# Slot schedule for splitting the last context chunk in the key/value projection loop

A Trainium2 kernel in raw Bass, reviewed for correctness before it was run.

## The reference

~~~python
import numpy as np
import jax
import jax.numpy as jnp
def _softmax(x, axis=-1):
    return jax.nn.softmax(x, axis=axis)
def _gelu(x):
    return jax.nn.gelu(x, approximate=True)
def _silu(x):
    return jax.nn.silu(x)
def _sigmoid(x):
    return jax.nn.sigmoid(x)
def _layernorm(x, axis=-1, eps=1e-05):
    m = jnp.mean(x, axis=axis, keepdims=True)
    v = jnp.var(x, axis=axis, keepdims=True)
    return (x - m) / jnp.sqrt(v + eps)
def _scatter_add(tgt, idx, src, axis=0):
    return tgt.at[idx].add(src)
def _segment_sum(src, seg, n):
    return jax.ops.segment_sum(src, seg, n)
kernel_name = 'mk_perceiver_d1_seqx_r2_62171c'
def setup_inputs(seed: int=0):
    np.random.seed(seed)
    _w = jnp.asarray
    def _rec_inputs():
        import jax
        import jax.numpy as jnp
        _rk = jax.random.key(seed)
        x = -0.0002928 + 1 * jax.random.normal(jax.random.fold_in(_rk, 1), (1, 512, 512), jnp.float32)
        _lenS = 512 - jax.random.randint(jax.random.fold_in(_rk, 7), (1,), 0, max(1, 512 // 4) + 1, jnp.int32)
        _lenS2 = 8192 - jax.random.randint(jax.random.fold_in(_rk, 8), (1,), 0, max(1, 8192 // 4) + 1, jnp.int32)
        _ctx_1024P = jax.random.normal(jax.random.fold_in(_rk, 11), (1, 16, 512), jnp.float32)
        _ctx_1024c = jax.random.dirichlet(jax.random.fold_in(_rk, 511), 0.3 * jnp.ones((16,), jnp.float32), (1, 8192))
        _ctx_1024t = jnp.einsum('bsk,bkd->bsd', _ctx_1024c, _ctx_1024P)
        _ctx_1024t = _ctx_1024t * jax.lax.rsqrt(jnp.mean(jnp.square(_ctx_1024t)) + 1e-12) * 0.953939
        ctx_1024 = 4.13588e-05 + 0.999923 * (_ctx_1024t + 0.3 * jax.random.normal(jax.random.fold_in(_rk, 611), (1, 8192, 512), jnp.float32))
        itok_BxS_0_4095 = jax.random.randint(jax.random.fold_in(_rk, 12), (1, 512), 0, 2048, jnp.int32)
        itok_BxS2_1_4095 = jax.random.randint(jax.random.fold_in(_rk, 13), (1, 8192), 1, 2048, jnp.int32)
        return (x, ctx_1024, itok_BxS_0_4095, itok_BxS2_1_4095)
    x, ctx_1024, itok_BxS_0_4095, itok_BxS2_1_4095 = _rec_inputs()
    def _L0_xattn_setup():
        import jax, jax.numpy as jnp
        import numpy as np
        N_EMBED = 512
        N_HEAD = 16
        HEAD_DIM = N_EMBED // N_HEAD
        ROPE_BASE = 10000.0
        def rotate_half(x):
            x1, x2 = jnp.split(x, 2, axis=-1)
            return jnp.concatenate((-x2, x1), axis=-1)
        def rope_cos_sin(position_ids):
            inv_freq = 1.0 / ROPE_BASE ** (jnp.arange(0, HEAD_DIM, 2, dtype=jnp.float32) / HEAD_DIM)
            freqs = position_ids.astype(jnp.float32)[:, :, None] * inv_freq[None, None, :]
            emb = jnp.concatenate((freqs, freqs), axis=-1)
            return (jnp.cos(emb), jnp.sin(emb))
        def apply_rope(x, cos, sin):
            cos = cos[:, None, :, :]
            sin = sin[:, None, :, :]
            return x * cos + rotate_half(x) * sin
        key = jax.random.key(seed)
        ks = jax.random.split(key, 10)
        B, Tx, Ty = (4, 512, 1024)
        x = jax.random.normal(ks[0], (B, Tx, N_EMBED), dtype=jnp.float32)
        y = jax.random.normal(ks[1], (B, Ty, N_EMBED), dtype=jnp.float32)
        x_pos = jnp.sort(jax.random.randint(ks[2], (B, Tx), 0, 2048), axis=-1)
        y_pos = jnp.sort(jax.random.randint(ks[3], (B, Ty), 0, 2048), axis=-1)
        s = 1.0 / np.sqrt(N_EMBED)
        W_q = jax.random.normal(ks[4], (N_EMBED, N_EMBED), dtype=jnp.float32) * s
        b_q = jnp.zeros((N_EMBED,), dtype=jnp.float32)
        W_kv = jax.random.normal(ks[5], (N_EMBED, 2 * N_EMBED), dtype=jnp.float32) * s
        b_kv = jnp.zeros((2 * N_EMBED,), dtype=jnp.float32)
        W_o = jax.random.normal(ks[6], (N_EMBED, N_EMBED), dtype=jnp.float32) * s
        b_o = jnp.zeros((N_EMBED,), dtype=jnp.float32)
        return {'x': x, 'y': y, 'W_q': W_q, 'b_q': b_q, 'W_kv': W_kv, 'b_kv': b_kv, 'W_o': W_o, 'b_o': b_o, 'x_pos': x_pos, 'y_pos': y_pos}
    _L0_xattn_all = _L0_xattn_setup()
    _L0_xattn_in = {k: v for k, v in _L0_xattn_all.items() if k in ('W_q', 'b_q', 'W_kv', 'b_kv', 'W_o', 'b_o')}
    del _L0_xattn_all
    def _L0_attn_setup():
        import jax, jax.numpy as jnp
        import numpy as np
        import math
        RIEMANN_ZEROS_IM = (14.134725142, 21.022039639, 25.01085758, 30.424876126, 32.935061588, 37.586178159, 40.918719012, 43.327073281, 48.005150881, 49.773832478, 52.970321478, 56.446247697, 59.347044003, 60.831778525, 65.112544048, 67.079810529, 69.546401711, 72.067157674, 75.704690699, 77.144840069, 79.33737502, 82.910380854, 84.735492981, 87.425274613, 88.809111208, 92.491899271, 94.651344041, 95.870634228, 98.831194218, 101.317851006, 103.72553804, 105.446623052)
        D_MODEL = 512
        N_HEADS = 16
        D_HEAD = D_MODEL // N_HEADS
        N_PAIRS = D_HEAD // 2
        _gamma = np.asarray(RIEMANN_ZEROS_IM[:N_PAIRS], dtype=np.float32)
        INV_FREQ = jnp.asarray(1.0 / (_gamma / _gamma[0]))
        def _rotate(x, cos, sin):
            x1 = x[..., 0::2]
            x2 = x[..., 1::2]
            rx1 = x1 * cos - x2 * sin
            rx2 = x1 * sin + x2 * cos
            return jnp.stack([rx1, rx2], axis=-1).reshape(x.shape)
        key = jax.random.key(seed)
        k1, k2, k3 = jax.random.split(key, 3)
        b, n = (4, 1024)
        x = jax.random.normal(k1, (b, n, D_MODEL), dtype=jnp.float32)
        w_qkv = jax.random.normal(k2, (D_MODEL, 3 * D_MODEL), dtype=jnp.float32) / math.sqrt(D_MODEL)
        w_o = jax.random.normal(k3, (D_MODEL, D_MODEL), dtype=jnp.float32) / math.sqrt(D_MODEL)
        log_scale = jnp.zeros((N_HEADS,), dtype=jnp.float32)
        return {'x': x, 'w_qkv': w_qkv, 'w_o': w_o, 'log_scale': log_scale}
    _L0_attn_all = _L0_attn_setup()
    _L0_attn_in = {k: v for k, v in _L0_attn_all.items() if k in ('w_qkv', 'w_o', 'log_scale')}
    del _L0_attn_all
    def _L0_ffn_setup():
        import jax, jax.numpy as jnp
        import numpy as np
        TOPK = 4
        key = jax.random.key(seed)
        ks = jax.random.split(key, 9)
        B, T, D = (4, 1024, 512)
        E, H = (32, 128)
        HS = H * TOPK
        s = lambda k, shape, fan: jax.random.normal(k, shape, dtype=jnp.float32) / np.sqrt(fan)
        return {'x': jax.random.normal(ks[0], (B, T, D), dtype=jnp.float32), 'router_w': s(ks[1], (E, D), D), 'router_bias': jnp.zeros((E,), dtype=jnp.float32), 'gate_w': s(ks[2], (E, H, D), D), 'up_w': s(ks[3], (E, H, D), D), 'down_w': s(ks[4], (E, D, H), H), 'sgate_w': s(ks[5], (HS, D), D), 'sup_w': s(ks[6], (HS, D), D), 'sdown_w': s(ks[7], (D, HS), HS)}
    _L0_ffn_all = _L0_ffn_setup()
    _L0_ffn_in = {k: v for k, v in _L0_ffn_all.items() if k in ('router_w', 'router_bias', 'gate_w', 'up_w', 'down_w', 'sgate_w', 'sup_w', 'sdown_w')}
    del _L0_ffn_all
    return {'x': x, 'ctx_1024': ctx_1024, 'itok_BxS_0_4095': itok_BxS_0_4095, 'itok_BxS2_1_4095': itok_BxS2_1_4095, 'L0_xattn_W_q': _L0_xattn_in['W_q'], 'L0_xattn_b_q': _L0_xattn_in['b_q'], 'L0_xattn_W_kv': _L0_xattn_in['W_kv'], 'L0_xattn_b_kv': _L0_xattn_in['b_kv'], 'L0_xattn_W_o': _L0_xattn_in['W_o'], 'L0_xattn_b_o': _L0_xattn_in['b_o'], 'L0_attn_w_qkv': _L0_attn_in['w_qkv'], 'L0_attn_w_o': _L0_attn_in['w_o'], 'L0_attn_log_scale': _L0_attn_in['log_scale'], 'L0_ffn_router_w': _L0_ffn_in['router_w'], 'L0_ffn_router_bias': _L0_ffn_in['router_bias'], 'L0_ffn_gate_w': _L0_ffn_in['gate_w'], 'L0_ffn_up_w': _L0_ffn_in['up_w'], 'L0_ffn_down_w': _L0_ffn_in['down_w'], 'L0_ffn_sgate_w': _L0_ffn_in['sgate_w'], 'L0_ffn_sup_w': _L0_ffn_in['sup_w'], 'L0_ffn_sdown_w': _L0_ffn_in['sdown_w']}
def reference(x, ctx_1024, itok_BxS_0_4095, itok_BxS2_1_4095, L0_xattn_W_q, L0_xattn_b_q, L0_xattn_W_kv, L0_xattn_b_kv, L0_xattn_W_o, L0_xattn_b_o, L0_attn_w_qkv, L0_attn_w_o, L0_attn_log_scale, L0_ffn_router_w, L0_ffn_router_bias, L0_ffn_gate_w, L0_ffn_up_w, L0_ffn_down_w, L0_ffn_sgate_w, L0_ffn_sup_w, L0_ffn_sdown_w):
    import jax
    import jax.numpy as jnp
    def _L0_xattn_ref(x, y, W_q, b_q, W_kv, b_kv, W_o, b_o, x_pos, y_pos):
        import jax, jax.numpy as jnp
        import numpy as np
        N_EMBED = 512
        N_HEAD = 16
        HEAD_DIM = N_EMBED // N_HEAD
        ROPE_BASE = 10000.0
        def rotate_half(x):
            x1, x2 = jnp.split(x, 2, axis=-1)
            return jnp.concatenate((-x2, x1), axis=-1)
        def rope_cos_sin(position_ids):
            inv_freq = 1.0 / ROPE_BASE ** (jnp.arange(0, HEAD_DIM, 2, dtype=jnp.float32) / HEAD_DIM)
            freqs = position_ids.astype(jnp.float32)[:, :, None] * inv_freq[None, None, :]
            emb = jnp.concatenate((freqs, freqs), axis=-1)
            return (jnp.cos(emb), jnp.sin(emb))
        def apply_rope(x, cos, sin):
            cos = cos[:, None, :, :]
            sin = sin[:, None, :, :]
            return x * cos + rotate_half(x) * sin
        B, Tx, C = x.shape
        Ty = y.shape[1]
        q = x @ W_q + b_q
        kv = y @ W_kv + b_kv
        k, v = jnp.split(kv, 2, axis=-1)
        q = q.reshape(B, Tx, N_HEAD, HEAD_DIM).transpose(0, 2, 1, 3)
        k = k.reshape(B, Ty, N_HEAD, HEAD_DIM).transpose(0, 2, 1, 3)
        v = v.reshape(B, Ty, N_HEAD, HEAD_DIM).transpose(0, 2, 1, 3)
        cos_q, sin_q = rope_cos_sin(x_pos)
        cos_k, sin_k = rope_cos_sin(y_pos)
        q = apply_rope(q, cos_q, sin_q)
        k = apply_rope(k, cos_k, sin_k)
        scale = 1.0 / np.sqrt(HEAD_DIM)
        scores = jnp.einsum('bhqd,bhkd->bhqk', q, k) * scale
        attn = jax.nn.softmax(scores, axis=-1)
        out = jnp.einsum('bhqk,bhkd->bhqd', attn, v)
        out = out.transpose(0, 2, 1, 3).reshape(B, Tx, C)
        return out @ W_o + b_o
    def _L0_attn_ref(x, w_qkv, w_o, log_scale):
        import jax, jax.numpy as jnp
        import numpy as np
        import math
        RIEMANN_ZEROS_IM = (14.134725142, 21.022039639, 25.01085758, 30.424876126, 32.935061588, 37.586178159, 40.918719012, 43.327073281, 48.005150881, 49.773832478, 52.970321478, 56.446247697, 59.347044003, 60.831778525, 65.112544048, 67.079810529, 69.546401711, 72.067157674, 75.704690699, 77.144840069, 79.33737502, 82.910380854, 84.735492981, 87.425274613, 88.809111208, 92.491899271, 94.651344041, 95.870634228, 98.831194218, 101.317851006, 103.72553804, 105.446623052)
        D_MODEL = 512
        N_HEADS = 16
        D_HEAD = D_MODEL // N_HEADS
        N_PAIRS = D_HEAD // 2
        _gamma = np.asarray(RIEMANN_ZEROS_IM[:N_PAIRS], dtype=np.float32)
        INV_FREQ = jnp.asarray(1.0 / (_gamma / _gamma[0]))
        def _rotate(x, cos, sin):
            x1 = x[..., 0::2]
            x2 = x[..., 1::2]
            rx1 = x1 * cos - x2 * sin
            rx2 = x1 * sin + x2 * cos
            return jnp.stack([rx1, rx2], axis=-1).reshape(x.shape)
        b, n, d = x.shape
        qkv = (x @ w_qkv).reshape(b, n, 3, N_HEADS, D_HEAD)
        q, k, v = (qkv[:, :, 0], qkv[:, :, 1], qkv[:, :, 2])
        q = q.transpose(0, 2, 1, 3)
        k = k.transpose(0, 2, 1, 3)
        v = v.transpose(0, 2, 1, 3)
        scale = jnp.exp(log_scale)
        pos = jnp.arange(n, dtype=jnp.float32)
        theta = pos[None, None, :, None] * INV_FREQ[None, None, None, :] * scale[None, :, None, None]
        cos, sin = (jnp.cos(theta), jnp.sin(theta))
        q = _rotate(q, cos, sin)
        k = _rotate(k, cos, sin)
        scores = jnp.einsum('bhqd,bhkd->bhqk', q, k) / math.sqrt(D_HEAD)
        causal = jnp.tril(jnp.ones((n, n), dtype=bool))
        scores = jnp.where(causal[None, None], scores, -jnp.inf)
        attn = jax.nn.softmax(scores, axis=-1)
        out = jnp.einsum('bhqk,bhkd->bhqd', attn, v)
        out = out.transpose(0, 2, 1, 3).reshape(b, n, d)
        return out @ w_o
    def _L0_ffn_ref(x, router_w, router_bias, gate_w, up_w, down_w, sgate_w, sup_w, sdown_w):
        import jax, jax.numpy as jnp
        import numpy as np
        TOPK = 4
        B, T, D = x.shape
        flat = x.reshape(B * T, D)
        logits = flat.astype(jnp.float32) @ router_w.T + router_bias
        scores = jax.nn.softmax(logits, axis=-1)
        topk_scores, topk_idx = jax.lax.top_k(scores, TOPK)
        topk_scores = topk_scores / jnp.clip(topk_scores.sum(axis=-1, keepdims=True), 1e-12, None)
        h = jax.nn.silu(jnp.einsum('nd,ehd->neh', flat, gate_w)) * jnp.einsum('nd,ehd->neh', flat, up_w)
        expert_out = jnp.einsum('neh,edh->ned', h, down_w)
        sel = jnp.take_along_axis(expert_out, topk_idx[:, :, None], axis=1)
        out = (sel * topk_scores.astype(flat.dtype)[:, :, None]).sum(axis=1)
        out = out + jax.nn.silu(flat @ sgate_w.T) * (flat @ sup_w.T) @ sdown_w.T
        return out.reshape(B, T, D)
    x = x + _L0_xattn_ref(_layernorm(x, axis=-1), ctx_1024, L0_xattn_W_q, L0_xattn_b_q, L0_xattn_W_kv, L0_xattn_b_kv, L0_xattn_W_o, L0_xattn_b_o, itok_BxS_0_4095, itok_BxS2_1_4095)
    x = x + _L0_attn_ref(_layernorm(x, axis=-1), L0_attn_w_qkv, L0_attn_w_o, L0_attn_log_scale)
    x = x + _L0_ffn_ref(_layernorm(x, axis=-1), L0_ffn_router_w, L0_ffn_router_bias, L0_ffn_gate_w, L0_ffn_up_w, L0_ffn_down_w, L0_ffn_sgate_w, L0_ffn_sup_w, L0_ffn_sdown_w)
    return x
_drawn_inputs = setup_inputs
def setup_inputs(seed=0):
    import zlib
    import numpy as np
    out = dict(_drawn_inputs(seed))
    spreads = {'L0_xattn_b_q': (0.0, 0.419),
     'L0_xattn_b_kv': (0.0, 0.1),
     'L0_xattn_b_o': (0.0, 0.1),
     'L0_attn_log_scale': (0.0, 0.1),
     'L0_ffn_router_bias': (0.0, 0.1)}
    factors = {}
    for name, (base, spread) in spreads.items():
        noise = np.random.default_rng([zlib.crc32(name.encode()), seed]).standard_normal(out[name].shape)
        drawn = base * np.exp(spread * noise) if base else spread * noise
        out[name] = jnp.asarray(drawn.astype(out[name].dtype))
    for name, factor in factors.items():
        out[name] = (out[name] * factor).astype(out[name].dtype)
    return out
~~~

## The kernel before

This version failed with a data race:

~~~text
RaceCondition: Single-core race (core 0)
WRITE(R1) without proper synchronization with prior op READ(R1) which is Pool instruction #242, but this WRITE is only synchronized with Pool instructions through #239.
Prior Instruction I-6949 :  PL TensorTensor wait:S[act_done]>=478 out=[dt.float32r@R3_set:[[2048, 128], [1, 2048]]] in=[dt.float32@y0_set:[[2048, 128], [1, 2048]], dt.float32@R1_set:[[2048, 128], [1, 2048]]] op=AluOpType.subtract  update:S[pool_done]++1
Current Instruction I-6951 : ACT TensorCopy out=[dt.float32r@R1_set+1536:[[2048, 128], [1, 512]]] in=[dt.float32@y0_set+1536:[[2048, 128], [1, 512]]]  update:S[act_done]++1
~~~

Parts that the change does not touch are left out, as marked.

~~~python
import math
from contextlib import ExitStack
import concourse.bass as bass
from concourse import mybir
F32 = mybir.dt.float32
F32R = mybir.dt.float32r
I32 = mybir.dt.int32
ALU = mybir.AluOpType
ACT = mybir.ActivationFunctionType
AX = mybir.AxisListType.X
T = 512
D = 512
NKEY = 8192
NCH = 16
NE = 36
SCALE = 1.0 / math.sqrt(32.0)
EPS = 1e-5
MAGIC = 12582912.0
INV2PI = 0.15915494309189535
P2A = 6.28125
P2B = 0.0019350051879882812
P2C = 3.019915981956753e-07
HALF_PI = 1.5707963267948966
NEG = -1.0e30
class Engine:
# ... lines 26 to 42 left out
    def last(self):
        return (self.sem, self.n) if self.n else None
class Lane:
    def __init__(self, sem):
        self.sem, self.n = sem, 0
    def dma(self, q, out, in_):
        out, in_ = (a.bitcast(F32) if a.dtype == F32R else a for a in (out, in_))
        q.e.dma_start(out, in_).then_inc(self.sem, 16)
        self.n += 16
        return (self.sem, self.n)
def build(nc, A, out):
    top = ExitStack()
    with top:
        def sem(name):
            return top.enter_context(nc.semaphore(name))
        PE = Engine(nc.tensor, sem("pe_done"))
        DV = Engine(nc.vector, sem("dve_done"))
        AC = Engine(nc.scalar, sem("act_done"))
        PL = Engine(nc.gpsimd, sem("pool_done"))
        SP = Engine(nc.sync, sem("sp_done"))
# ... lines 63 to 66 left out
        def stack():
            st = ExitStack()
            def sb(name, shape, dt=F32):
                return st.enter_context(nc.sbuf_tensor(name, shape, dt))
# ... lines 71 to 89 left out
        kscr = nc.dram_tensor("kscr", (4, NCH, 2, 128, 512), F32, kind="Internal").ap()
        vscr = nc.dram_tensor("vscr", (4, NCH, 128, 512), F32, kind="Internal").ap()
        cscr = nc.dram_tensor("cscr", (8, 2, 2, 16, 2, 512), F32, kind="Internal").ap()
        qscr = nc.dram_tensor("qscr", (4, 128, 4, 512), F32, kind="Internal").ap()
        wscr = nc.dram_tensor("wscr", (NE, 512), F32, kind="Internal").ap()
        PS = top.enter_context(nc.psum_tensor("PS", [128, 8, 512], F32))
# ... lines 96 to 99 left out
        X = sbp("X", [128, 4, 512])
# ... lines 101 to 151 left out
        R = [sbc(f"R{i}", [128, 4, 512], F32R) for i in range(4)]
# ... lines 153 to 230 left out
        for hf in range(2):
            for s in range(2):
                for t, src in ((0, cosv), (1, nn if s == 0 else sinv)):
                    t_cscr = l_t[hf].dma(SP, cscr[:, hf, s, :, t, :], src[:, hf * 512:(hf + 1) * 512])
        t_cscr = [(l.sem, l.n) for l in l_t]
# ... lines 236 to 290 left out
        l_ko = lane("l_ko")
        l_lo = lane("l_lo")
        l_vo = lane("l_vo")
        yin, yhm, ylm, csm = {}, {}, {}, {}
        k_use, kh_out, kl_out, v_out, khm, khd_m, kl_m = {}, {}, {}, {}, {}, {}, {}
        kev, ropes = {}, {}
        halves = [(i + 16) % 32 for i in range(32)]
        maxfree, cycle, half = [None] * 3, [0], {}
        bank = [0, [None, None]]
        slot, events = [0], {}
        def at_slot(n, fn, *a_):
            events.setdefault(n, []).append((fn, a_))
        def tick():
            for fn, a_ in events.pop(slot[0], []):
                fn(*a_)
            slot[0] += 1
        def load_y(c):
            if c < NCH:
                SP.wait(yhm.get(c - 1), ylm.get(c - 1))
                yin[c] = load_input(c)
        def load_cs(c):
            if c < NCH:
                SP.wait(ropes.get((c - 2, 3)))
                for r in range(0, 128, 32):
                    csm[c] = l_cs[c % 2].dma(SP, cs[c % 2][r:r + 32, :, :],
                                             cscr[c // 2, c % 2].rearrange("s f t n -> (s f) t n"))
        def y_high(c, k):
            AC.wait(yin[c], k_use.get(c - 2))
            yhm[c] = AC.sig(nc.scalar.copy(yh[c % 2][:, k, :], y[0][:, k, :]))
        def y_low(c):
            PL.wait(yin[c], k_use.get(c - 2), yhm[c])
            ylm[c] = PL.sig(nc.gpsimd.tensor_tensor(yl[c % 2][:, :, :], y[0][:, :, :], yh[c % 2][:, :, :].bitcast(F32),
                                                    ALU.subtract))
            load_y(c + 1)
        def rope(c, g):
            x, z, ct = kr[c % 2][:, g, :], ks[:, g, :], cs[c % 2]
            DV.wait(kev[c][g], t_wqs, ropes.get((c - 1, g)))
            m = DV.sig(nc.vector.stream_shuffle(z, x, halves))
            E = PL if c else DV
            E.wait(m, csm[c])
            a = E.sig(E.e.tensor_tensor(x, x, ct[:, 0, :], ALU.mult))
            b_ = E.sig(E.e.tensor_tensor(z, z, ct[:, 1, :], ALU.mult))
            E.wait(a, b_)
            ropes[c, g] = E.sig(E.e.tensor_tensor(x, x, z, ALU.add))
            E.wait(ropes[c, g], max_last.get(c - 2))
            khd_m[c, g] = E.sig(E.e.tensor_tensor(khd[c % 2][:, g, 512:768], x[:, 0:256], x[:, 256:512], ALU.subtract))
            if g == 3:
                load_cs(c + 2)
        def key_high(c, g):
            x_ = khd[c % 2]
            AC.wait(ropes[c, g], max_last.get(c - 2), kh_out.get(c - 2))
            khm[c, g] = AC.sig(nc.scalar.copy(x_[:, g, 0:512], kr[c % 2][:, g, :]))
        def key_low(c):
            PL.wait(khm[c, 3], kl_out.get(c - 1), k_use[-1])
            kl_m[c] = PL.sig(nc.gpsimd.tensor_tensor(kl[:, :, :], kr[c % 2][:, :, :], kh[c % 2][:, :, :].bitcast(F32),
                                                     ALU.subtract))
            SP.wait(khm[c, 3])
            kh_out[c] = l_ko.dma(SP, kscr[:, c, 0].rearrange("g p n -> p g n"), kh[c % 2][:, :, :])
            SP.wait(kl_m[c])
            kl_out[c] = l_lo.dma(SP, kscr[:, c, 1].rearrange("g p n -> p g n"), kl[:, :, :])
        def score_pairs(c, g, qp, which, left, right):
            for t in range(2):
                qt = 2 * qp + t
                for hd in range(4):
                    rows = slice(32 * hd, 32 * hd + 32)
                    keys = slice(256, 512) if hd // 2 == which else slice(512, 768)
                    o = PS[:, 2 * (left if hd // 2 == which else right) + hd % 2, t * 256:(t + 1) * 256]
                    ins = nc.tensor.matmul(o, qh[rows, g, qt * 128:(qt + 1) * 128], khd[c % 2][rows, g, keys],
                                           start=True, stop=True)
            return PE.sig(ins)
        def relu(i, b, m):
            AC.wait(m)
            return AC.sig(nc.scalar.activation(rel[i][:, :, :, :],
                                               PS[:, 2 * b:2 * b + 2, :].rearrange("p j (t n) -> p j t n", t=2), ACT.Relu))
        def larger(c, g, qp, hp, i, b, *marks):
            DV.wait(*marks)
            for j in range(2):
                for t in range(2):
                    m = DV.sig(nc.vector.tensor_tensor_reduce(
                        out=rel[i][:, j, t, :], in0=PS[:, 2 * b + j, t * 256:(t + 1) * 256], in1=rel[i][:, j, t, :],
                        scale=1.0, scalar=NEG, op0=ALU.add, op1=ALU.max,
                        accum_out=mpart[:, 4 * (2 * hp + j) + g, 2 * qp + t, c:c + 1]))
            return m
        def maxima_1(c, i):
            g, qp = i // 2, i % 2
            r = [(cycle[0] + j) % 3 for j in range(3)]
            PE.wait(qhm[g], khm[c, g], khd_m[c, g], maxfree[r[0]], maxfree[r[1]])
            m = score_pairs(c, g, qp, 0, r[0], r[1])
            half[c, i] = r, relu(0, r[1], m)
        def maxima_2(c, i):
            g, qp = i // 2, i % 2
            r, t_r = half.pop((c, i))
            cycle[0] += 1
            PE.wait(maxfree[r[2]], t_r)
            max_last[c] = m = score_pairs(c, g, qp, 1, r[1], r[2])
            maxfree[r[2]] = t_l = relu(1, r[2], m)
            maxfree[r[1]] = larger(c, g, qp, 1, 0, r[1], m, t_r)
            maxfree[r[0]] = larger(c, g, qp, 0, 1, r[0], t_l)
        angle_steps, trig, wave = [], [None] * 4, {}
        def load_positions():
            SP.wait(t_cscr, list(qrot.values()))
            wave["pos"] = l_a.dma(SP, cosv[:, 0:512], A["c_pos"].to_broadcast([128, 512]))
        def first_angle():
            DV.wait(wave["pos"], t_ex)
            wave["pr"] = DV.sig(nc.vector.tensor_scalar(cosv[:, 512:1024], cosv[:, 0:512], cst[:, 2:3], None, ALU.mult))
        def angle_step(g, k):
            a, n_ = cs2[:, 1, g, :], cs2[:, 0, g, :]
            DV.wait(trig[g] if k else wave["pr"])
            if k == 0:
                ins = nc.vector.tensor_scalar(a, cosv[:, 512:1024], ex[:, g:g + 1], None, ALU.mult)
            elif k == 1:
                ins = nc.vector.tensor_scalar(n_, a, INV2PI, MAGIC, ALU.mult, ALU.add)
            elif k == 2:
                ins = nc.vector.tensor_scalar(n_, n_, MAGIC, None, ALU.subtract)
            elif k < 6:
                ins = nc.vector.scalar_tensor_tensor(a, n_, -(P2A, P2B, P2C)[k - 3], a, ALU.mult, ALU.add)
            else:
                ins = nc.vector.tensor_scalar(a, a, 3.1415925, -3.1415925, ALU.min, ALU.max)
            trig[g] = DV.sig(ins)
        def wave_step(g, k):
            a, n_ = cs2[:, 1, g, :], cs2[:, 0, g, :]
            AC.wait(wave[g, k - 1] if k else trig[g])
            if k == 0:
                ins = nc.scalar.activation(n_, a, ACT.Abs)
            elif k == 1:
                ins = nc.scalar.activation(a, a, ACT.Sin, scale=cst[:, 20:21])
            else:
                ins = nc.scalar.activation(n_, n_, ACT.Sin, scale=-1.0, bias=hpi[:, 0:1])
            wave[g, k] = AC.sig(ins)
        max_last = {}
        kp = [kh[0], kl, kh[1]]
        vt = [qe[:, i, :].rearrange("p (j n) -> p j n", j=4) for i in range(3)]
        l_qs = [lane(f"l_qs{i}") for i in range(2)]
        l_k = [lane(f"l_k{i}") for i in range(3)]
        l_v = [lane(f"l_v{i}") for i in range(3)]
        NB = 4 * NCH
        l_nm = [lane(f"l_nm{g}") for g in range(4)]
        t_qst, t_nmg, t_qmx, nm_free = {}, {}, {}, {}
        def hot(n):
            for _ in range(n):
                nc.tensor.matmul(PS[:, 7, :], qh[:, 0, 0:128], qh[:, 0, :], start=True, stop=True)
        def load_queries():
            SP.wait(k_use[NCH - 1], k_use[NCH - 2], qout)
            for i, w_ in enumerate((0, 1, 0)):
                for j, x_ in enumerate((Wh, Wl)):
                    t_qst[j] = l_qs[j].dma(SP, x_[32 * i:32 * i + 32, :, :].rearrange("p a b -> p (a b)")
                                           .rearrange("p (h m) -> p h m", h=2),
                                           qscr[w_].rearrange("(j h p) g n -> p j h (g n)", j=2, h=2)[:, j])
        def maxima_out(g):
            DV.wait(DV.last())
            t_nmg[g] = DV.sig(nc.vector.tensor_reduce(nm[:, g:16:4, :], mpart[:, g:16:4, :, :], AX, ALU.max, negate=True))
        def maxima_rows(g):
            PE.wait(t_nmg[g], bank[1][0], nm_free.get(g - 1))
            for qt in range(4):
                ins = nc.tensor.transpose(PS[0:4, 6, qt * 128:(qt + 1) * 128], nm[:, g:16:4, qt], ident[:, :])
            AC.wait(PE.sig(ins))
            nm_free[g] = m = AC.sig(nc.scalar.copy(nmT[32 * g:32 * g + 4, :], PS[0:4, 6, :]))
            SP.wait(m, k_use[NCH - 1], k_use[NCH - 2])
            for j, x_ in enumerate((Wh, Wl)):
                t_qmx[g] = l_nm[g].dma(SP, x_[96:97, :, :].rearrange("p a b -> p (a b)")
                                       .rearrange("p (h g n) -> p h g n", h=2, g=4)[:, :, g, :],
                                       nmT[32 * g + 2 * j:32 * g + 2 * j + 2, :])
        kin, vin, qk_use, pv_use = {}, {}, {}, {}
        def load_k(n):
            if n >= NB:
                return
            g, c = n // NCH, n % NCH
            i = n % 3
            SP.wait(pv_use.get(n - 3), qk_use.get(n - 3))
            for row, part in ((0, 0), (32, 0), (64, 1)):
                kin[n] = l_k[i].dma(SP, kp[i][row:row + 32, :, :], kscr[g, c, part].rearrange("(h p) n -> p h n", h=4))
            vin[n] = l_v[i].dma(SP, vt[i], vscr[g, c].rearrange("p (j n) -> p j n", j=4))
        yin[1], yhm[0], ylm[0] = t_y1, t_y0s, t_y0s
        SP.wait(t_cscr[0])
        load_cs(0)
        SP.wait(t_cscr[1])
        load_cs(1)
        PE.wait(t_wks)
        def at(u, m, fn, *a_):
            at_slot(12 * u + m, fn, *a_)
        def first_key(c):
            return 8 * c - (4 if c == NCH - 1 else 0)
        for g, u in enumerate((4, 5, 7, 9)):
            at(u, 0, rope, 0, g)
            at(u, 1, rotate_query, g)
            at(u + 1, 4, key_high, 0, g)
            at(u + 1, 8, query_high, g)
        at(12, 0, query_low)
        at(26, 0, load_positions)
        at(28, 0, first_angle)
        for g in range(4):
            for k in range(7):
                at(29 + 7 * g + k, 0, angle_step, g, k)
            for k in range(3):
                at(64 + 3 * g + k, 11, wave_step, g, k)
        for c in range(NCH):
            if c + 1 < NCH:
                d = 0 if c else 4
                for k, (u, m) in enumerate(((0, 9), (1, 4), (1, 9), (2, 4))):
                    at(8 * c + u + d, m - (7 if c == 14 else 0), y_high, c + 1, k)
                at(8 * c + 2 + d, 4 - (8 if c == 14 else 0), y_low, c + 1)
            for g in range(4):
                if c:
                    at(first_key(c) + g + 1, 10, rope, c, g)
                    at(first_key(c) + g + 5, 4, key_high, c, g)
            at(first_key(c) + (8 if c else 11), 5, key_low, c)
            for i in range(8):
                n = 8 * c + i
                m = max(12 * (6 + n), 12 * 10 + 11 * n) - 2 * max(0, n - 8 * 14)
                at_slot(m + 2, maxima_1, c, i)
                at_slot(m + 7, maxima_2, c, i)
                if c == NCH - 1 and i % 2:
                    at_slot(m + 9, maxima_out, i // 2)
                    at_slot(m + 17, maxima_rows, i // 2)
        order = [(c, u) for c in range(NCH - 2) for u in range(8)]
        order += [(NCH - 2 + v % 2, 4 * h + u) for h in range(2) for v in range(2) for u in range(4)]
        for c, u in order:
            kev.setdefault(c, [])
            if True:
                if c == 0 and u == 3:
                    query_input()
                if c == 0 and u == 4:
                    k_use[-1] = project_queries()
                    maxfree[0], maxfree[2] = ev[3], ev[1]
                    t_wvs = split(wv[:, :, :], Wh[:, :, 512:1024], Wl[:, :, 512:1024], t_wv)
                    PE.wait(t_wvs)
                b = bank[0] % 2
                bank[0] += 1
                PE.wait(yhm[c], ylm[c], bank[1][b])
                H, L = yh[c % 2], yl[c % 2]
                if u < 4:
                    ins = mm3(PS[:, 6 + b, :], lambda k: Wh[:, k, u * 128:(u + 1) * 128],
                              lambda k: Wl[:, k, u * 128:(u + 1) * 128], lambda k: H[:, k, :], lambda k: L[:, k, :], 4,
                              between=tick)
                else:
                    j = u - 4
                    ins = mm3(PS[:, 6 + b, :], lambda k: H[:, k, j * 128:(j + 1) * 128],
                              lambda k: L[:, k, j * 128:(j + 1) * 128], lambda k: Wh[:, k, 512:1024],
                              lambda k: Wl[:, k, 512:1024], 4, between=tick)
                m = PE.sig(ins)
                k_use[c] = m
                AC.wait(m)
                if u < 4:
                    AC.wait(kl_m.get(c - 2), list(qrot.values()) if c == 1 else None)
                    m = AC.sig(nc.scalar.activation(kr[c % 2][:, u, :], PS[:, 6 + b, :], ACT.Identity,
                                                    bias=cst[:, 12 + u:13 + u]))
                    kev[c].append(m)
                else:
                    AC.wait(v_out.get(c - 1))
                    m = AC.sig(nc.scalar.copy(vo[0][:, :, (u - 4) * 128:(u - 3) * 128],
                                              PS[:, 6 + b, :].rearrange("p (g n) -> p g n", g=4)))
                bank[1][b] = m
                tick()
            if u == 7:
                SP.wait(m)
                v_out[c] = l_vo.dma(SP, vscr[:, c].rearrange("g p n -> p g n"), vo[0][:, :, :])
                if c == NCH - 1:
                    load_queries()
        PE.wait(bank[1][1])
        while events:
            tick()
            if slot[0] % 3 == 0:
                hot(1)
        load_k(0)
        load_k(1)
        barrier(l_qs + l_k + l_v + l_nm)
        s1b.close()
        s1.close()
        s2, sb2 = stack()
        P = [sb2(f"P{i}", [128, 4, 512]) for i in range(4)]
        acc = [[sb2(f"acc{g}{i}", [128, 4, 512]) for i in range(2)] for g in range(2)]
        rec = sb2("rec", [128, 512])
        on = [sb2(f"on{i}", [128, 512]) for i in range(2)]
        t_k1 = [PL.sig(nc.gpsimd.memset(kp[i][96:97, :, :].bitcast(F32), 1.0)) for i in range(3)]
        t_wo = l_w.dma(SP, acc[1][0][:, :, :], A["wo_x"].rearrange("(k p) n -> p k n", p=128))
        spfree = [None, None, None]
        npair = 0
        Pfree, expm, accm = {}, {}, {}
        O, DEN = PS[:, 6, :], PS[:, 7, :]
        dfree = None
        total = NB * 4
        PE.wait(list(t_qst.values()), t_k1, t_ones)
        accfree = [None, None]
        final = {}
        def on_pe(kt):
            return kt % 8 == 7
        def denominators(g):
            PE.wait(accm[64 * g + 62], accm[64 * g + 61])
            for i in range(2):
                for hd in range(4):
                    ins = nc.tensor.matmul(PS[32 * hd:32 * hd + 32, 7, :], ones[:, :], acc[g % 2][i][:, hd, :],
                                           start=False, stop=i == 1)
            accfree[g % 2] = final[g] = PE.sig(ins)
        def outputs(g):
            DV.wait(final[g])
            m_ = DV.sig(nc.vector.reciprocal(rec[:, :], DEN))
            DV.wait(m_, onm[g])
            free = m_
            o = on[g % 2]
            m_ = DV.sig(nc.vector.tensor_tensor(o[:, :], o[:, :], rec[:, :], ALU.mult))
            DV.wait(m_)
            m_ = DV.sig(nc.vector.tensor_scalar(o[:, :], o[:, :], cst[:, 16 + g:17 + g], None, ALU.add))
            DV.wait(m_)
            m_ = DV.sig(nc.vector.tensor_copy(R[0][:, g, :], o[:, :]))
            DV.wait(m_)
            return free, DV.sig(nc.vector.tensor_tensor(R[1][:, g, :], o[:, :], R[0][:, g, :].bitcast(F32), ALU.subtract))
        onm = {}
        def scores(p):
            s, pr = p // 2, p % 2
            n, j = s // 4, s % 4
            g = s // 64
            b = p % 3
            PE.wait(kin[n], spfree[b], t_qmx[g])
            for i in range(2):
                hd = 2 * pr + i
                ins = nc.tensor.matmul(PS[:, 2 * b + i, :], kp[n % 3][0:97, hd, j * 128:(j + 1) * 128],
                                       Qs(slice(0, 97), 4 * hd + g), start=True, stop=True)
            m = PE.sig(ins)
            if j == 3:
                qk_use[n] = m
            AC.wait(m, Pfree.get(s - 4), accm.get(s - 4))
            expm[s, pr] = spfree[b] = AC.sig(nc.scalar.activation(
                P[s % 4][:, 2 * pr:2 * pr + 2, :], PS[:, 2 * b:2 * b + 2, :], ACT.Exp, scale=SCALE))
        def add_up(s):
            g, kt = s // 64, s % 64
            if on_pe(kt):
                return
            nth = kt - kt // 8
            a = acc[g % 2][nth % 2]
            before = [q for q in range(s - 1, s - 5, -1) if q >= 0 and not on_pe(q)][1] if nth >= 2 else None
            DV.wait(expm[s, 0], expm[s, 1])
            if nth < 2:
                DV.wait(accfree[g % 2], t_wos if g == 1 else None)
                accm[s] = DV.sig(nc.vector.tensor_copy(a[:, :, :], P[s % 4][:, :, :]))
            else:
                DV.wait(accm[before])
                accm[s] = DV.sig(nc.vector.tensor_tensor(a[:, :, :], a[:, :, :], P[s % 4][:, :, :], ALU.add))
        def values(z):
            n, j = z // 4, z % 4
            g, kt = z // 64, z % 64
            PE.wait(vin[n], expm[z, 0], expm[z, 1])
            if kt == 0:
                PE.wait(onm.get(g - 1))
            for hd in range(4):
                ins = nc.tensor.matmul(PS[32 * hd:32 * hd + 32, 6, :], vt[n % 3][:, j, 32 * hd:32 * hd + 32],
                                       P[z % 4][:, hd, :], start=kt == 0, stop=kt == 63)
            if kt == 63:
                m = PE.sig(ins)
                AC.wait(m)
                onm[g] = AC.sig(nc.scalar.copy(on[g % 2][:, :], O))
            if on_pe(kt):
                if kt == 7:
                    PE.wait(dfree)
                for hd in range(4):
                    ins = nc.tensor.matmul(PS[32 * hd:32 * hd + 32, 7, :], ones[:, :], P[z % 4][:, hd, :],
                                           start=kt == 7, stop=False)
            Pfree[z] = pv_use[n] = PE.sig(ins)
            if j == 3:
                load_k(n + 3)
        load_k(2)
        queue, turn = [], 0
        for p in range(2 * total):
            scores(p)
            if p % 2:
                add_up(p // 2)
                queue.append(p // 2)
                if p // 2 == 8:
                    t_wos = split(acc[1][0][:, :, :], R[2][:, :, :], R[3][:, :, :], t_wo, None, PL)
            if p % 3 < 2:
                continue
            turn += 1
            for _ in range(1 + (turn % 2 == 0)):
                if len(queue) > 2:
                    z = queue.pop(0)
                    values(z)
                    if z >= 64 and z % 64 == 1:
                        denominators(z // 64 - 1)
                    if z >= 64 and z % 64 == 2:
                        dfree, t_ot = outputs(z // 64 - 1)
        for z in queue:
            values(z)
        denominators(3)
        dfree, t_ot = outputs(3)
        PE.wait(expm[total - 1, 0], expm[total - 1, 1])
        warm(26, 0)
        barrier()
        s2.close()
        two.close()
        me, sbe = stack()
        W = [sbe(f"We{i}", [128, 1536]) for i in range(3)]
        l_e = [lane(f"l_e{i}") for i in range(3)]
        rw = sbe("rw", [128, 4, 32])
        rwh = sbe("rwh", [128, 4, 32], F32R)
        rwl = sbe("rwl", [128, 4, 32], F32R)
        rb = sbe("rb", [128, 32])
        sq, sbq = stack()
        V2 = sbq("V2", [128, 4, 512])
        QK = [[sbq(f"QK{i}{w_}", [128, 4, 512], F32R) for w_ in "hl"] for i in range(2)]
        def project(extra, xn, hT, lT, between=None):
            if extra is not None:
                for qt in range(4):
# ... lines 692 to 780 left out
        for part in range(3):
            PE.wait(t_ws[part], t_xT)
            evs[part] = []
            for u in range(4):
                o = PS[:, (4 if part != 1 else 0) + u, :]
                if part == 2:
                    PE.wait(evs[0][u])
                    if u == 0:
                        pairfree[0], pairfree[1] = evs[1][1], evs[1][3]
                if part < 2:
                    ins = mm3(o, lambda k: w3h[part][:, k, u * 128:(u + 1) * 128],
                              lambda k: w3l[part][:, k, u * 128:(u + 1) * 128],
                              lambda k: R[0][:, k, :], lambda k: R[1][:, k, :], 4)
                else:
                    ins = mm3(o, lambda k: R[0][:, k, u * 128:(u + 1) * 128], lambda k: R[1][:, k, u * 128:(u + 1) * 128],
                              lambda k: w3h[2][:, k, :], lambda k: w3l[2][:, k, :], 4, between=between_values)
                AC.wait(PE.sig(ins), t_ws[part])
                if part == 0:
                    ins = nc.scalar.mul(qk[0][:, u, :], o, SCALE)
                else:
                    ins = nc.scalar.copy((qk[1] if part == 1 else V2)[:, u, :], o)
                evs[part].append(AC.sig(ins))
                if part < 2:
# ... lines 804 to 878 left out
        for i, x_ in enumerate(early):
            row_maxima(*x_, i % 4 if i < len(early) - 4 else i % 3)
        shifts(0)
        late = {g: [(g + 2, qt, hp) for qt in (0, 1, 2, 3) for hp in range(2)] for g in range(2)}
# ... lines 883 to 1001 left out
        for e in range(NE + 2):
            if e < NE:
                if e >= 1:
                    split_e(e + 1)
                H, L = Eh[e % 4], El[e % 4]
# ... lines 1007 to 1019 left out
                G, U = PS[:, 4 + 2 * (e % 2), :], PS[:, 5 + 2 * (e % 2), :]
# ... lines 1021 to 1028 left out
            if e >= 2:
                z = e - 2
                PE.wait(hm[z])
                H, L = Eh[z % 4][:, 1024:1536], El[z % 4][:, 1024:1536]
# ... lines 1033 to 1048 left out
INV_FREQ = None
def kernel(**inputs):
# ... lines 1051 to 1054 left out
    I = {k: np.asarray(v) for k, v in inputs.items()}
# ... lines 1056 to 1105 left out
    for name, a in ar.items():
        a = np.ascontiguousarray(a)
        feed["in_" + name] = a
        A[name] = nc.dram_tensor("in_" + name, a.shape, _mybir.dt.from_np(a.dtype), kind="ExternalInput").ap()
    out = nc.dram_tensor("out_0", (1, 512, 512), _mybir.dt.float32, kind="ExternalOutput").ap()
# ... lines 1111 to 1114 left out
~~~

## The change

Each context chunk after the first is split into a rounded high part on ScalarE, in four column blocks, and a low remainder on GpSimd. Both are placed by slot number inside the projection matmul stream. The last two chunks are interleaved, so chunk 15 must be ready four units early and its split is moved forward. The change places the GpSimd remainder of chunk 15 in the same slot as the fourth ScalarE block, as chunks 1 to 14 do.

~~~diff
--- before.py
+++ after.py
@@ -487,9 +487,9 @@
             if c + 1 < NCH:
                 d = 0 if c else 4
                 for k, (u, m) in enumerate(((0, 9), (1, 4), (1, 9), (2, 4))):
                     at(8 * c + u + d, m - (7 if c == 14 else 0), y_high, c + 1, k)
-                at(8 * c + 2 + d, 4 - (8 if c == 14 else 0), y_low, c + 1)
+                at(8 * c + 2 + d, 4 - (7 if c == 14 else 0), y_low, c + 1)
             for g in range(4):
                 if c:
                     at(first_key(c) + g + 1, 10, rope, c, g)
                     at(first_key(c) + g + 5, 4, key_high, c, g)
~~~

## The check

The check is the build for the chip, then a run in the instruction-level simulator with its race detector on. The run must end, and the outputs must be finite and agree with the reference within bounds. The ways it can end:

A. it passes
B. a data race: two accesses to the same memory (SBUF, PSUM or DRAM) that nothing orders, a PSUM bank conflict among them
C. a semaphore race: a wait that different increments can meet, or an increment or clear that is not ordered with a wait and can change what the wait sees
D. deadlock or hang: instructions wait on each other for ever, whether the build finds the cycle, the simulator stops, or the run times out
E. NaN or inf turns up in an output or on the way
F. wrong values: finite, but they differ from the reference by more than the check allows
G. a read of memory that was never written or still holds another tile's data, or an access out of bounds
H. the build refuses the kernel: no space, an operand or instruction that the hardware rules do not allow, or a check of the builder such as low-precision accumulation
I. the chip stops the program with an error

## The review, before the run

**The reported race.** With c = 14, `y_high(15, k)` uses `m - 7` on (0,9), (1,4), (1,9), (2,4). That gives slots 1346, 1353, 1358 and 1365.

The old `y_low` slot was 12·114 + 4 − 8 = 1364, one before the fourth block. GpSimd therefore read all of `yh[1]` (R1) with `yhm[15]` holding only the third mark. ScalarE then wrote R1+1536 with nothing ordering it after that read. This matches the two instructions in the message.

The new slot is 12·114 + 4 − 7 = 1365. `at_slot` appends and `tick` runs the list in order. The `y_high` loop registers before `y_low`, so the fourth copy is emitted first. `PL.wait(yin[c], k_use.get(c - 2), yhm[c])` then takes the fourth ScalarE mark, and that cumulative count covers all four copies. Other chunks already share slot (2,4) this way.

**Reuse of `yh[1]` and `yl[1]`.** Chunk 13's last unit is 111, which ends at slot 1343. At slot 1346 `k_use[13]` is final. PE waited on `ylm[13]` before reading, so GpSimd's old read of R1 is covered too. Safe.

**Reuse of `y[0]`.** `load_y(15)` is called from `y_low(14)` at slot 1276 and waits on `yhm[14]` and `ylm[14]`. `load_y(16)` does nothing. Safe.

**Consumer.** Chunk 15's first unit is 116, slot 1392, and does `PE.wait(yhm[c], ylm[c], bank[1][b])`. Both marks exist by slot 1365. Safe.

**Engine order.** On GpSimd `y_low(15)` follows `key_low(13)` at 1349 and precedes `rope(14,0)` at 1366. The ScalarE copies it waits for depend only on an earlier load and on unit 111. No cycle.

**Code after the old stopping point**, worked through because the earlier run ended before it:

- `rope(15,0)` is at 1414. It writes `khd[1]` under `max_last.get(13)`, whose last update is at 72 + 12·111 + 7 = 1411. Three slots of margin; safe.
- For n ≥ 112, m = 296 + 10n. `maxima_1(14,2g)` is at 1418 + 20g, after `key_high(14,g)` at 1408 + 12g. `maxima_1(15,2g)` is at 1498 + 20g, after 1456 + 12g.
- `key_low(14)` is at 1445 and `khm[14,3]` is at 1444. `key_low(15)` is at 1493 and `khm[15,3]` is at 1492.
- The evacuation of chunk 15 into `kr[1]` waits on `kl_m[13]`, emitted at 1349.
- `vo[0]`: chunk 14's V units are 120–123 and chunk 15's are 124–127. Each waits on the previous `v_out`, already issued.
- `maxima_rows(0)` is at 1506 + 17 = 1523, the closing tick of unit 126. Bank 6 has just been evacuated, `bank[1][0]` is that mark, and unit 127 uses bank 7. Safe, with no slack.
- That call's DMA waits on `k_use[15]` as of unit 126, while unit 127 still reads `Wh[:, k, 512:1024]`. For g = 0 the flat ranges are 0–511 and 2048–2559. These are a = 0 and a = 2 with b < 512, the key columns, last read in unit 119. The bytes are disjoint.
- `maxima_rows(1)` is at 1543, after all units, so its `k_use[15]` is final.
- `hot` writes bank 7 only after `PE.wait(bank[1][1])`.

**Numerics, shapes, space.** No operand, dtype, allocation or arithmetic changes. The fourth block now enters the remainder with its proper high part.

**Least trusted.** `load_k(0)` and `load_k(1)` are issued before the barrier, into `kp[0] = kh[0]` and `kp[1] = kl`. The `kh_out[14]` and `kl_out[15]` DMAs read those buffers, and no visible wait names either mark. All are SP DMAs, and SP's waits in `maxima_rows(3)` and `key_low(15)` cover the compute engines. Whether the detector accepts same-queue order here cannot be read from the shown code. The edit does not touch this, and the structure does not depend on the one-slot move.

Chances: A 0.86, B 0.08, C 0.01, D 0.01, E 0.005, F 0.02, G 0.005, H 0.005, I 0.005.

Forecast: A

## The result

The version failed with a semaphore race.

~~~text
SemaphoreRace: Activation (I-7447) waits for semaphore $117 l_ko >= 224, which can be met by SP (I-6866) (incremented it to 224) and also by SP (I-7383) (incremented it to 240): on hardware the wait may pass after either.
~~~

## The repair

A later version passed the same check. Against the failing version:

~~~diff
--- before.py
+++ after.py
@@ -282,19 +282,19 @@
             AC.wait(qrot[g])
             qhm[g] = AC.sig(nc.scalar.copy(qh[:, g, :], qe[:, g, :]))
         def query_low():
             DV.wait(qhm[3], qrot[3])
             t_ql = DV.sig(nc.vector.tensor_tensor(ql[:, :, :], qe[:, :, :], qh[:, :, :].bitcast(F32), ALU.subtract))
             SP.wait(qhm[3], t_ql)
             qout.append(write_parts(SP, l_q, (qh, ql)))
         qout = []
         l_cs = [lane(f"l_cs{i}") for i in range(2)]
-        l_ko = lane("l_ko")
+        l_ko = [lane(f"l_ko{i}") for i in range(2)]
         l_lo = lane("l_lo")
         l_vo = lane("l_vo")
         yin, yhm, ylm, csm = {}, {}, {}, {}
         k_use, kh_out, kl_out, v_out, khm, khd_m, kl_m = {}, {}, {}, {}, {}, {}, {}
         kev, ropes = {}, {}
         halves = [(i + 16) % 32 for i in range(32)]
         maxfree, cycle, half = [None] * 3, [0], {}
         bank = [0, [None, None]]
         slot, events = [0], {}
@@ -339,19 +339,19 @@
         def key_high(c, g):
             x_ = khd[c % 2]
             AC.wait(ropes[c, g], max_last.get(c - 2), kh_out.get(c - 2))
             khm[c, g] = AC.sig(nc.scalar.copy(x_[:, g, 0:512], kr[c % 2][:, g, :]))
         def key_low(c):
             PL.wait(khm[c, 3], kl_out.get(c - 1), k_use[-1])
             kl_m[c] = PL.sig(nc.gpsimd.tensor_tensor(kl[:, :, :], kr[c % 2][:, :, :], kh[c % 2][:, :, :].bitcast(F32),
                                                      ALU.subtract))
             SP.wait(khm[c, 3])
-            kh_out[c] = l_ko.dma(SP, kscr[:, c, 0].rearrange("g p n -> p g n"), kh[c % 2][:, :, :])
+            kh_out[c] = l_ko[c % 2].dma(SP, kscr[:, c, 0].rearrange("g p n -> p g n"), kh[c % 2][:, :, :])
             SP.wait(kl_m[c])
             kl_out[c] = l_lo.dma(SP, kscr[:, c, 1].rearrange("g p n -> p g n"), kl[:, :, :])
         def score_pairs(c, g, qp, which, left, right):
             for t in range(2):
                 qt = 2 * qp + t
                 for hd in range(4):
                     rows = slice(32 * hd, 32 * hd + 32)
                     keys = slice(256, 512) if hd // 2 == which else slice(512, 768)
                     o = PS[:, 2 * (left if hd // 2 == which else right) + hd % 2, t * 256:(t + 1) * 256]
@@ -545,19 +545,21 @@
                 SP.wait(m)
                 v_out[c] = l_vo.dma(SP, vscr[:, c].rearrange("g p n -> p g n"), vo[0][:, :, :])
                 if c == NCH - 1:
                     load_queries()
         PE.wait(bank[1][1])
         while events:
             tick()
             if slot[0] % 3 == 0:
                 hot(1)
+        SP.wait(max_last[NCH - 2], kh_out[NCH - 2], v_out[NCH - 1], qout)
         load_k(0)
+        SP.wait(kh_out[NCH - 1], kl_out[NCH - 1])
         load_k(1)
         barrier(l_qs + l_k + l_v + l_nm)
         s1b.close()
         s1.close()
         s2, sb2 = stack()
         P = [sb2(f"P{i}", [128, 4, 512]) for i in range(4)]
         acc = [[sb2(f"acc{g}{i}", [128, 4, 512]) for i in range(2)] for g in range(2)]
         rec = sb2("rec", [128, 512])
         on = [sb2(f"on{i}", [128, 512]) for i in range(2)]
~~~

## Which parts matter

Each of these was run through the same check:

- only the part of the repair at lines 554 to 555 (from `load_k(0)`) of the failing version: failed with a semaphore race, as before
- the repair without its part at lines 554 to 555 (from `load_k(0)`) of the failing version: failed with a data race ("RaceCondition: Single-core race (core 0) / WRITE(kl) without proper synchronization with prior op READ(kl) that updates l_lo to 256, but this WRITE only waited on l_lo >= 240. Both are SDMA packets (numbered per (queue, engine) ring, over the whole run, in the order their producers registered them): prior is packets on HWDGE queue of SP (qSPDynamicHW) engines 0,1,2,3,4,5,6,7,8,9,10,11,12,13,14,15 (#143 on engine 0); current is packets on HWDGE queue of SP (qSPDynamicHW) engines 0,1,2,3,4,5,6,7,8,9,10,11,12,13,14,15 (#163 on engine 0): the two DMAs spray ")

## Why

**Which wait it is.** Each `l_ko.dma` adds 16, so `kh_out[c]` is the mark 16·(c+1). The value 224 is `kh_out[13]` and 240 is `kh_out[14]`. In the printed code only `key_high(15, g)` waits for 224, through `AC.wait(ropes[c, g], max_last.get(c - 2), kh_out.get(c - 2))`.

**Order in the schedule.** `first_key(15)` is 116, because the last two chunks are interleaved.
- `key_low(13)`, which issues `kh_out[13]`: slot 1349.
- `rope(15, 0..2)`: slots 1414, 1426, 1438.
- `key_low(14)`, which issues `kh_out[14]`: slot 1445.
- `rope(15, 3)`: slot 1450.
- `key_high(15, 0)`, the first wait for 224: slot 1456.

When ScalarE waits for 224, SP may already have issued the second DMA on the same semaphore. Before that issue SP waits for `khm[14,3]`, which follows a wait for `kh_out[12]`, not `kh_out[13]`. So no wait shown establishes that DMA 13 is complete, and increments from both DMAs can make up the count. That is the message.

**Why earlier chunks were accepted.** This is inferred. They also have `kh_out[c-1]` issued before `key_high(c, 0)`: for c = 2 to 14, `key_low(c-1)` is at slot 96c + 5 and `key_high(c, 0)` at 96c + 64. There, however, `rope(c, 0)` at 96c + 22 follows `key_low(c-1)` on GpSimd.

That `key_low` waits for `kl_out[c-2]`, a DMA issued after `kh_out[c-2]` on the same SP queue. The DMA skill page says an engine's semaphore write lands only after its earlier writes. `ropes[c, 0]` therefore already implies that `kh_out[c-2]` is done. For chunk 15, `rope(15, 0..2)` precede `key_low(14)` and the chain is missing.

**Relation to the change.** The edit moved only `y_low(15)`. The old race is no longer the one reported. The `l_ko` lines and slots are untouched. The earlier run stopped at I-6951, before the wait at I-7447.

**The repair.** `l_ko = [lane(f"l_ko{i}") for i in range(2)]` with `l_ko[c % 2].dma` puts chunks 13 and 14 on different semaphores. The next DMA on chunk 13's lane is `kh_out[15]`. It is issued after `khm[15,3]`, which follows the wait for `kh_out[13]`. Each lane then has at most one DMA whose completion is unknown. This is a cure, not a silencing: the wait can be met only by the DMA it names.

The part runs decide the rest. The `load_k` waits alone leave the semaphore race as it was. The lanes without those waits remove it and expose a second fault, a data race on `kl`. `load_k(1)` writes `kp[1]`, which is `kl`, while `kl_out[15]` (mark 256) may still read it. SP knew only 240, that is `kl_out[14]`, through `kl_m[15]`. `kl_out[NCH - 1]` in the second added `SP.wait` orders that pair.

**Not settled.** No run separates the members of the two added waits, so the need for `max_last[NCH - 2]`, `kh_out[NCH - 2]`, `v_out[NCH - 1]`, `qout` and `kh_out[NCH - 1]` is not shown. Which `g` I-7447 belongs to depends on `Engine.wait`, which is left out; `g` = 0 is the first in order.

## On a chip

It could do harm: the DMA skill page says that two DMAs in flight on one semaphore can fill each other's count, and reports stale data from this on trn2. Here ScalarE could overwrite `khd[1][:, g, 0:512]`, which `kh[1]` appears to view (its definition is left out), while `kh_out[13]` still reads it, leaving wrong keys of chunk 13 in `kscr`. That DMA is issued about 100 slots before the wait, so the window looks unlikely to be hit, but no chip run shows either outcome.

## The review in hindsight

The review was right that the edit closes the reported race, and right to go on past the old stopping point. It missed the fault in its own list there: "`key_low(14)` is at 1445 and `khm[14,3]` is at 1444", beside "`rope(15,0)` is at 1414" and chunk 15's `key_high` at "1456 + 12g". Each of these was checked only for its producer being emitted first.

The third term of `key_high`'s wait, `kh_out.get(c - 2)`, was never counted. `l_ko = lane("l_ko")` is one semaphore for two alternating buffers. With 1445 before 1456, the DMA to 240 can be issued before the wait for 224 is met. `SP.wait(khm[c, 3])` does not cover DMA 13, and with 1414 before 1445 neither does `ropes[15, 0]`. That was visible before any run, yet C got 0.01.

Its least trusted place, `load_k(0)` and `load_k(1)` with "no visible wait names either mark", held a real second fault. The part run rejects the `kl` write for lack of the `kl_out[15]` mark. The review still kept A at 0.86, noting "The edit does not touch this", which was no evidence: the earlier run had stopped before reaching that code.

## What to carry to other kernels

For every DMA semaphore, ask at each wait whether the next DMA on it can be issued before the awaited one is known to be complete; if so, give each buffer in flight its own semaphore. Ask it again for trips whose order differs from the steady loop, since an interleaved tail can drop an ordering that the other trips got indirectly. When a run stopped at its first race, the code after that point is untested, and fixing that race says nothing about it.
